# A change to a kernel

A Trainium2 kernel in raw Bass. Each change is traced through the code before it is run; then its result is given, and at the end why.

## The inputs

The reference program's inputs, by name, type and shape:

~~~text
x: float32 [64, 512, 512]
ctx_1024: float32 [64, 77, 512]
L0_xattn_Wq: float32 [512, 16, 32]
L0_xattn_Wk: float32 [512, 4, 32]
L0_xattn_Wv: float32 [512, 4, 32]
L0_xattn_Wo: float32 [32, 512]
L0_ffn_weight: float32 [512, 512]
L0_ffn_bias: float32 [512]
~~~

## The kernel

This version passes the check below. Parts that the changes do not touch are left out, as marked.

~~~python
from contextlib import ExitStack
import numpy as np
import concourse.bass as bass
from concourse import mybir
B, S, E = 64, 512, 512
CTX = 77
HEADS, GROUPS, D = 4, 4, 32
HD = HEADS * D
P = 128
EC = E // P
TPB = S // P
NP_ = B * TPB // 2
NT = B * TPB
SC = HEADS * CTX
VC = D + 2
CHUNKS = 3
CR = -(-SC // CHUNKS)
STARTS = [c * CR if (c + 1) * CR <= SC else SC - CR for c in range(CHUNKS)]
CROWS = B * CTX
CT = CROWS // P
CLAST = CROWS - CT * P
XS = 4
UN = 2 * XS
GRP = NP_ // UN
SLOTS = 16
KEPT = SLOTS
RING = SLOTS // XS
ZEROED = 5
BR = 9
CHEAD = 16
CTAIL = (CT - 6) // 4 * 4
PROJ, SCORE, VALUE, HEAD, RESID, STAT, RSTD = range(7)
EPS = 1e-5
MAGIC = float(12582912 + 0x6600)
HALF_OFFSET = 1536.0
ROPE_BASE = 10000.0
def segments():
    out = []
    for c, start in enumerate(STARTS):
        for h in range(HEADS):
            lo, hi = max(c * CR, CTX * h), min(start + CR, CTX * (h + 1))
            if lo < hi:
                out.append((c, lo - start, hi - lo, h, lo - CTX * h))
    return out
def build(nc, x, ctx_in, wq, wk, wv, wo, fw, fb, ident_d, qcos_d, qsin_d, kcos_d, ksin_d, out):
    F32, F32R = mybir.dt.float32, mybir.dt.float32r
    F16, BF16 = mybir.dt.float16, mybir.dt.bfloat16
    ALU, ACT, AX = mybir.AluOpType, mybir.ActivationFunctionType, mybir.AxisListType
    SEGS = segments()
    K_DMAS, V_DMAS = HEADS, len(SEGS)
# ... lines 51 to 54 left out
    with stack:
        def sb(name, shape, dt=F32):
            return stack.enter_context(nc.sbuf_tensor(name, shape, dt))
        def pb(name):
            return stack.enter_context(nc.psum_tensor(name, [P, 512], F32))
        def sem(name):
            return stack.enter_context(nc.semaphore(name))
        k_scr = nc.dram_tensor("k_scr", (P, 2, CROWS), F32, kind="Internal").ap()
        v_scr = nc.dram_tensor("v_scr", (CROWS, HEADS, VC), F32, kind="Internal").ap()
        x_sb = sb("x_sb", [P, XS, TPB, E])
        with nc.sbuf_tensor("wkv_parts", [P, 2, EC, 2 * HD], F32R) as wkv_r, \
                nc.sbuf_tensor("cT_parts", [P, 2, 2, EC, P], F32R) as cT_parts:
            pass
        PARTS = 2 * EC * 2 * HD + 2 * 2 * EC * P
        x1_sb = sb("x1_sb", [P, SLOTS * TPB * E])
        xT_sb = sb("xT_sb", [P, 2, EC, P])
# ... lines 71 to 97 left out
        rs2 = sb("rs2", [P, NT])
        cols = sb("cols", [P, 8])
        row_sb = sb("row_sb", [1, P + 2])
        ident = sb("ident", [P, P])
        ident16 = sb("ident16", [P, P], F16)
        ones_sb = sb("ones_sb", [P, P])
        qcos = sb("qcos", [P, TPB, D])
        qsin = sb("qsin", [P, TPB, D])
        wqs = sb("wqs", [P, EC, HD])
        wst = sb("wst", [P, E], F32R)
        wbar = sb("wbar", [P, D])
        wT = sb("wT", [P, EC, E], F16)
        bones = sb("bones", [BR, P], BF16)
        brow = sb("brow", [BR, E], BF16)
        rcol = sb("rcol", [BR, 8])
        a16 = sb("a16", [BR, 1], BF16)
        at = [PARTS]
        def early(*shape):
            n = int(np.prod(shape))
            v = x1_sb[:, at[0]:at[0] + n]
            at[0] += n
            names = "abcd"[:len(shape)]
            return v.rearrange(f"p ({' '.join(names)}) -> p {' '.join(names)}",
                               **{k: s for k, s in zip(names, shape)})
        wq_m = early(HD)
        wq_sb = early(EC, HEADS, GROUPS, D)
        wkv = early(EC, 2, HD)
        kcos = early(CT + 1, D)
# ... lines 126 to 128 left out
        ks_sb = early(2, HD)
        ka_sb = early(2, HD)
        kb_sb = early(2, HD)
        kr_sb = early(2, HD)
        kT_sb = early(2, 2, P)
        kT_r = kT_sb.bitcast(F32R)
        v_sb = early(4, HEADS, VC)
        vw_sb = early(2, HEADS, D)
        wo4 = early(E)
        woc = early(E)
        wo_m = early(1)
        wo_t = early(D)
        fbias = early(E)[0:BR, :]
        bpart16 = early(E // 2).bitcast(BF16)[0:BR, :]
        fw_sb = early(EC, E)
        fneg = early(EC, E)
        fpos = early(EC, E)
        w16 = early(EC, E // 2).bitcast(F16)
        assert at[0] <= SLOTS * TPB * E
        qm_sb = x_sb[:, 3, :, :].rearrange("p (a b) e -> p a b e", a=2)
        q16T_sb = x_sb[:, 0, :, :].bitcast(F16).rearrange("p a (t c r) -> p (a t) c r", t=2, c=EC)
        u_sb = x_sb[:, 1, :, :]
        st_a = x_sb[:, 2, 0, 0:NT]
        bank = [pb(f"bank{n}") for n in range(8)]
        ident_in, ktable_in, qtable_in = sem("ident_in"), sem("ktable_in"), sem("qtable_in")
        wq_in, wkv_in, wo_in, fw_in, fb_in = (sem(n) for n in ("wq_in", "wkv_in", "wo_in", "fw_in", "fb_in"))
        c_in = [sem(f"c_in{n}") for n in range(4)]
        k_out = [sem(f"k_out{n}") for n in range(2)]
        v_out = [sem(f"v_out{n}") for n in range(4)]
        x_in = [sem(f"x_in{n}") for n in range(XS)]
        k_in = [sem(f"k_in{n}") for n in range(2)]
        v_in = [sem(f"v_in{n}") for n in range(2)]
        x1_out = [sem(f"x1_out{n}") for n in range(XS)]
        x1_in = [sem(f"x1_in{n}") for n in range(XS)]
        y_out = [sem(f"y_out{n}") for n in range(XS)]
        zeroed = sem("zeroed")
# ... lines 165 to 174 left out
        xT_done_t, xT_copied_t, q_done, q_copied = (
            sem(n) for n in ("xT_done_t", "xT_copied_t", "q_done", "q_copied"))
        rope_mul, qr_ready, qT_done, qT_copied = (
            sem(n) for n in ("rope_mul", "qr_ready", "qT_done", "qT_copied"))
        sc_done_t, mx_ready, sub_done_t, exp_done_t = (
            sem(n) for n in ("sc_done_t", "mx_ready", "sub_done_t", "exp_done_t"))
        pT_done_t, pT_copied_t, pv_done, pv_copied = (
            sem(n) for n in ("pT_done_t", "pT_copied_t", "pv_done", "pv_copied"))
        rinv_ready, o_part, o_ready, ost_ready, wq_mean, wq_centred = (
            sem(n) for n in ("rinv_ready", "o_part", "o_ready", "ost_ready", "wq_mean", "wq_centred"))
        wq_summed = sem("wq_summed")
        oT_done, oT_copied, y_done_t, added_t, sq_done, amax_done = (
            sem(n) for n in ("oT_done", "oT_copied", "y_done_t", "added_t", "sq_done", "amax_done"))
        bn_step, mv_ready, mean_ready = sem("bn_step"), sem("mv_ready"), sem("mean_ready")
        mid, var_ready, rs2_ready, scale_T, scale_row, scale_B, scale_ready, bias_ready = (
            sem(n) for n in ("mid", "var_ready", "rs2_ready", "scale_T", "scale_row", "scale_B",
                             "scale_ready", "bias_ready"))
        quant_01, quant_23, qT2_done, qT2_copied, ffn_done_t, scaled_t, sum_done_t = (
            sem(n) for n in ("quant_01", "quant_23", "qT2_done", "qT2_copied", "ffn_done_t", "scaled_t", "sum_done_t"))
        def at_least(eng, s, n):
            if isinstance(n, int) and n <= 0:
                return
            eng.wait_ge(s, n)
        def steps(eng, step):
            for k in range(UN):
                step(k, k, 0)
            with eng.Fori(1, GRP) as g:
                for k in range(UN):
                    step(g * UN + k, k, g)
            for k in range(RSTD):
                step(NP_ + k, k, GRP)
        def stage(i, k, g, lag):
            if isinstance(i, int) and not 0 <= i - lag < NP_:
                return None
            return i - lag, (k - lag) % UN, g + (k - lag) // UN
        def x1_at(kj, gj, t=None):
            off = (gj % RING) * (UN * 2 * E) + kj * 2 * E
            if t is None:
                return x1_sb[:, bass.ds(off, 2 * E)]
            return x1_sb[:, bass.ds(off + t * E, E)]
        def x1_turn(g, k):
            return ((g + (B - KEPT) // XS) % RING) * (XS * TPB * E) + k * TPB * E
        def stat_of(a, j, t, back):
            return a[:, bass.ds((j - SLOTS if back else j + B - KEPT) * TPB + t, 1)]
        block = stack.enter_context(nc.Block())
        @block.sync
        def _(sp):
            sp.dma_start(ctx_sb[:, 0, :], ctx_rows[0:P, :]).then_inc(c_in[0], 16)
            sp.dma_start(ident[:, :], ident_d).then_inc(ident_in, 16)
            sp.dma_start(wkv[:, :, 0, :], wk.rearrange("(c p) n -> p c n", p=P)).then_inc(wkv_in, 16)
            sp.dma_start(wkv[:, :, 1, :], wv.rearrange("(c p) n -> p c n", p=P)).then_inc(wkv_in, 16)
# ... lines 226 to 232 left out
            def ctx_load(j, n, rows=P):
                sp.wait_ge(cT_done, j + 1)
                sp.dma_start(ctx_sb[0:rows, n, :], ctx_rows[bass.ds((j + 4) * P, rows), :]).then_inc(c_in[n], 16)
            def kv_store(j, n):
                sp.wait_ge(klo_ready, j - 1)
                sp.wait_ge(v_copied, j + 1)
                sp.wait_ge(v_ready, j + 1)
                sp.dma_start(v_scr[bass.ds(j * P, P), :, :], v_sb[:, n, :, :]).then_inc(v_out[n], 16)
                sp.dma_start(k_scr[:, :, bass.ds((j - 2) * P, P)], kT_sb[:, n % 2, :, :])\
                  .then_inc(k_out[n % 2], 16)
            sp.wait_ge(zeroed, ZEROED)
            for n in range(4):
                ctx_load(n, n)
                if n < 2:
                    sp.wait_ge(v_copied, n + 1)
                    sp.wait_ge(v_ready, n + 1)
                    sp.dma_start(v_scr[n * P:n * P + P, :, :], v_sb[:, n, :, :]).then_inc(v_out[n], 16)
                else:
                    kv_store(n, n)
                if n == 0:
                    sp.dma_start(wq_sb.rearrange("p c h g d -> p c (h g d)"),
                                 wq.rearrange("(c p) h g d -> p c (h g d)", p=P)).then_inc(wq_in, 16)
                elif n == 2:
                    sp.dma_start(fw_sb, fw.rearrange("(c p) k -> p c k", p=P)).then_inc(fw_in, 16)
                    sp.dma_start(qcos[:, :, :], qcos_d).then_inc(qtable_in, 16)
                    sp.dma_start(qsin[:, :, :], qsin_d).then_inc(qtable_in, 16)
                    sp.dma_start(fbias, fb.unsqueeze(0).broadcast_to([BR, E])).then_inc(fb_in, 16)
            sp.dma_start(x_sb[:, 0, :, :], xv[0]).then_inc(x_in[0], 16)
            groups = (CT - 4) // 4
            with sp.Fori(1, groups) as g:
                for n in range(4):
                    ctx_load(g * 4 + n, n)
                    kv_store(g * 4 + n, n)
            for j in range(groups * 4, CT + 3):
                if j + 4 <= CT:
                    ctx_load(j, j % 4, P if j + 4 < CT else CLAST)
                if j in (CT - 5, CT - 2):
                    b = 1 + (j == CT - 2)
                    sp.dma_start(x_sb[:, b, :, :], xv[b]).then_inc(x_in[b], 16)
# ... lines 272 to 285 left out
            for k in range(XS):
                sp.sem_inc(x1_out[k], 16 * RING)
            def batch_step(b, k, g, load=True, store=True):
                at_least(sp, added_t, 4 * (b - XS) + 4)
                if load:
                    sp.dma_start(x_sb[:, k, :, :].rearrange("p t e -> p (t e)"),
                                 xv[bass.ds(b, 1)].rearrange("b p t e -> p (b t e)")).then_inc(x_in[k], 16)
                if store:
                    store_x1(b - XS, k, g - 1)
            def store_x1(b, k, g):
                sp.dma_start(ov[bass.ds(b, 1)].rearrange("b p t e -> p (b t e)"),
                             x1_sb[:, bass.ds((g % RING) * (XS * TPB * E) + k * TPB * E, TPB * E)])\
                  .then_inc(x1_out[k], 16)
            def kv_step(b, k):
                at_least(sp, sc_done_t, 4 * (b - 2) + 4)
                for h in range(HEADS):
                    sp.dma_start(k_blk[D * h:D * h + D, k % 2, :, CTX * h:CTX * h + CTX],
                                 k_scr[D * h:D * h + D, :, bass.ds(b * CTX, CTX)]).then_inc(k_in[k % 2], 16)
                at_least(sp, pv_done, 2 * (b - 2) + 2)
                for c, r, n, h, a in SEGS:
                    sp.dma_start(v_blk[r:r + n, k % 2, c, h, :], v_scr[bass.ds(b * CTX + a, n), h, :])\
                      .then_inc(v_in[k % 2], 16)
            kv_step(0, 0)
            kv_step(1, 1)
            batch_step(3, 3, 0, store=False)
            kv_step(2, 2)
            kv_step(3, 3)
            with sp.Fori(1, (B - KEPT) // XS + 1) as g:
                for k in range(XS):
                    batch_step(g * XS + k, k, g)
                    kv_step(g * XS + k, k)
            for b in range(B - KEPT + XS, B):
                batch_step(b, b % XS, b // XS, store=False)
                kv_step(b, b % XS)
            def result_out(g, k, b):
                sp.wait_ge(sum_done_t, (g * XS + k) * TPB + TPB)
                sp.dma_start(ov[bass.ds(b, 1)].rearrange("b p t e -> p (b t e)"),
                             x1_sb[:, bass.ds(x1_turn(g, k), TPB * E)]).then_inc(y_out[k], 16)
            def x1_back(g, k):
                sp.wait_ge(y_out[k], (g - RING) * 16 + 16)
                sp.dma_start(x1_sb[:, bass.ds(x1_turn(g, k), TPB * E)],
                             ov[bass.ds(g * XS + k - SLOTS, 1)].rearrange("b p t e -> p (b t e)"))\
                  .then_inc(x1_in[k], 16)
            for k in range(XS):
                sp.wait_ge(x1_out[k], 16 * RING + 16 * ((B - KEPT) // XS))
            LAG = 2
            for j in range(SLOTS):
# ... lines 333 to 349 left out
        def _(pool):
            pool.memset(ones_sb[:, :], 1.0).then_inc(zeroed, 1)
            pool.memset(v_sb[:, :, :, D + 1:D + 2], 1.0).then_inc(zeroed, 1)
            pool.memset(k_blk[:, :, :, :], 0.0).then_inc(zeroed, 1)
# ... lines 354 to 356 left out
            def swapped(ap):
                return ap.rearrange("p (a b) -> p a b", b=2)[:, :, ::-1]
            def ctx_step(j, n, rows=P):
                pool.wait_ge(k_copied, j + 1)
                at_least(pool, kr_ready, j - 1)
                for table, dst in ((kcos, ka_sb), (ksin, kb_sb)):
                    row = table[0:rows, bass.ds(j, 1), :]
                    pool.tensor_tensor(dst[0:rows, n, :].rearrange("p (h d) -> p h d", h=HEADS),
                                       ks_sb[0:rows, n, :].rearrange("p (h d) -> p h d", h=HEADS),
                                       row.broadcast_to([rows, HEADS, D]), ALU.mult).then_inc(k_mul, 1)
                at_least(pool, kT_done, j - 1)
                pool.wait_ge(k_mul, 2 * j + 2)
                pool.tensor_tensor(kr_sb[0:rows, n, :].rearrange("p (a b) -> p a b", b=2),
                                   ka_sb[0:rows, n, :].rearrange("p (a b) -> p a b", b=2),
                                   swapped(kb_sb[0:rows, n, :]), ALU.add).then_inc(kr_ready, 1)
            pool.wait_ge(ktable_in, 32)
            ctx_step(0, 0)
# ... lines 374 to 380 left out
            def step(i, k, g):
                proj, score, value, head, resid, stat, rstd = (stage(i, k, g, lag) for lag in range(RSTD + 1))
                if rstd:
                    j, kj, gj = rstd
                    pool.wait_ge(var_ready, j + 1)
                    pool.tensor_tensor(rs2[:, bass.ds(2 * j, 2)], ve2_sb[:, kj % 2, :], mhalf[:, :], ALU.pow)\
                        .then_inc(rs2_ready, 1)
                if head:
                    j, kj, gj = head
                    pool.wait_ge(rinv_ready, j + 1)
                    pool.tensor_tensor(pw_sb[:, :, :, :].rearrange("p t h d -> p (t h) d"),
                                       pv_sb[:, :, :, 0:D + 1].rearrange("p t h d -> p (t h) d"),
                                       rinv_sb[:, :, :].rearrange("p t h -> p (t h)").unsqueeze(2)
                                       .broadcast_to([P, 2 * HEADS, D + 1]), ALU.mult).then_inc(o_part, 1)
                    pool.wait_ge(o_part, 2 * j + 1)
                    pool.tensor_tensor(pw2_sb[:, :, :, :], pw_sb[:, :, 0:2, :], pw_sb[:, :, 2:4, :],
                                       ALU.add).then_inc(o_part, 1)
                if score:
                    j, kj, gj = score
# ... lines 400 to 402 left out
                if head:
                    j, kj, gj = head
                    pool.wait_ge(o_part, 2 * j + 2)
                    pool.tensor_tensor(o_sb[:, :, :], pw2_sb[:, :, 0, :], pw2_sb[:, :, 1, :],
                                       ALU.add).then_inc(o_ready, 1)
                    at_least(pool, oT_done, j)
                    pool.tensor_tensor(ost_sb[:, :, :, 0, :],
                                       pw2_sb[:, :, 0, 0:D].unsqueeze(2).broadcast_to([P, 2, 2, D]),
                                       pw2_sb[:, :, 1, 0:D].unsqueeze(2).broadcast_to([P, 2, 2, D]),
                                       ALU.add).then_inc(o_ready, 1)
                    pool.wait_ge(o_ready, 2 * j + 2)
                    pool.tensor_tensor(ost_sb[:, :, :, 1, :],
                                       o_sb[:, :, 0:D].unsqueeze(2).broadcast_to([P, 2, 2, D]),
                                       ost_sb[:, :, :, 0, :].bitcast(F32), ALU.subtract).then_inc(ost_ready, 1)
                    pool.tensor_tensor(mean1[:, bass.ds(2 * j, 2)], o_sb[:, :, D], negm[:, kj, :],
                                       ALU.subtract).then_inc(mean_ready, 1)
                if proj:
                    j, kj, gj = proj
                    at_least(pool, qT_done, j)
                    pool.wait_ge(q_copied, j + 1)
                    half = slice(2 * (kj % 2), 2 * (kj % 2) + 2)
                    for table, dst in ((qcos, qa_sb), (qsin, qb_sb)):
                        pool.tensor_tensor(dst[:, :].rearrange("p (t h d) -> p t h d", t=2, h=HEADS),
                                           q_sb[:, :].rearrange("p (t h d) -> p t h d", t=2, h=HEADS),
                                           table[:, half, :].unsqueeze(2).broadcast_to([P, 2, HEADS, D]),
                                           ALU.mult).then_inc(rope_mul, 1)
                    pool.wait_ge(rope_mul, 2 * j + 2)
                    pool.tensor_tensor(qa_sb[:, :].rearrange("p (a b) -> p a b", b=2),
                                       qa_sb[:, :].rearrange("p (a b) -> p a b", b=2),
                                       swapped(qb_sb[:, :]), ALU.add).then_inc(qr_ready, 1)
            steps(pool, step)
        @block.scalar
        def _(act):
            act.wait_ge(wkv_in, 32)
            act.activation(wkv_r[:, 0, :, :], wkv.rearrange("p c a n -> p c (a n)"), ACT.Copy).then_inc(whi_ready, 1)
            def ctx_step(j, m, rows=P):
                act.wait_ge(cT_done, j + 1)
                at_least(act, kv_done, j - 1)
                act.activation(cT_r[m][:, 0, :, 0:rows],
                               bank[m][:, :].rearrange("p (c r) -> p c r", c=EC)[:, :, 0:rows],
                               ACT.Copy).then_inc(cT_copied, 1)
            def ctx_late(j, n, g, rows=P):
                m = n % 2
                act.wait_ge(kv_done, j + 1)
                at_least(act, k_mul, 2 * (j - 1))
                act.activation(ks_sb[0:rows, m, :], bank[2 + m][0:rows, 0:HD], ACT.Copy).then_inc(k_copied, 1)
                at_least(act, v_out[n], 16 * g)
                act.activation(v_sb[0:rows, n, :, 0:D],
                               bank[2 + m][0:rows, HD:2 * HD].rearrange("p (h d) -> p h d", h=HEADS),
                               ACT.Copy).then_inc(v_copied, 1)
            def keys_out(j, m, g, rows=P):
                act.wait_ge(kT_done, j + 1)
                at_least(act, k_out[m], 16 * g)
                act.activation(kT_r[:, m, 0, 0:rows], bank[4 + m][:, 0:rows], ACT.Copy).then_inc(kT_copied, 1)
# ... lines 457 to 541 left out
            def quantise(g, k, back):
                j = g * XS + k
                if back:
                    act.wait_ge(x1_in[k], (g - RING) * 16 + 16)
                at_least(act, qT2_done, 2 * j - 1)
                for t in range(2):
                    act.activation(qm_sb[:, 0, t, :], x1_sb[:, bass.ds(x1_turn(g, k) + t * E, E)], ACT.Copy,
                                   bias=MAGIC, scale=stat_of(rs2, j, t, back)).then_inc(quant_01, 1)
            def scale_out(g, k, back):
                j = g * XS + k
                for t in range(TPB):
                    act.wait_ge(ffn_done_t, 4 * j + t + 1)
                    at_least(act, sum_done_t, 4 * j + t - 3)
                    act.activation(u_sb[:, t, :], bank[4 + t][:, :], ACT.Identity,
                                   bias=stat_of(mean1, j, t, back), scale=cols[:, 6:7]).then_inc(scaled_t, 1)
# ... lines 557 to 569 left out
        def _(dve):
            done = [0]
            def then(ins):
                done[0] += 1
                ins.then_inc(prep, 1)
                dve.wait_ge(prep, done[0])
            dve.wait_ge(whi_ready, 1)
            dve.tensor_tensor(wkv_r[:, 1, :, :], wkv.rearrange("p c a n -> p c (a n)"), wkv_r[:, 0, :, :].bitcast(F32),
                              ALU.subtract).then_inc(wlo_ready, 1)
            def low_ctx(j, m, rows=P):
                dve.wait_ge(cT_copied, j + 1)
                dve.tensor_tensor(cT_r[m][:, 1, :, 0:rows],
                                  bank[m][:, :].rearrange("p (c r) -> p c r", c=EC)[:, :, 0:rows],
                                  cT_r[m][:, 0, :, 0:rows].bitcast(F32), ALU.subtract).then_inc(clo_ready, 1)
            low_ctx(0, 0)
            low_ctx(1, 1)
# ... lines 586 to 588 left out
            dve.wait_ge(ident_in, 16)
            dve.tensor_scalar(wo_t[0:D, 0:D], ident[0:D, 0:D], wo_m[0:D, 0:1], None, ALU.mult).then_inc(wo_ready, 1)
            then(dve.tensor_scalar(woc[:, :], wo4[:, :], 1.0 / HEADS, wo_m[:, 0:1], ALU.mult, ALU.subtract))
            then(dve.tensor_copy(wst[:, :], woc[:, :]))
# ... lines 593 to 596 left out
            def ctx_step(j, n, g, rows=P):
                dve.wait_ge(v_copied, j + 1)
                dve.tensor_tensor(vw_sb[0:rows, n % 2, :, :], v_sb[0:rows, n, :, 0:D],
                                  wbar[0:rows, :].unsqueeze(1).broadcast_to([rows, HEADS, D]),
                                  ALU.mult).then_inc(kv_read, 1)
                at_least(dve, v_out[n], 16 * g)
                dve.wait_ge(kv_read, j + 1)
                dve.tensor_reduce(v_sb[0:rows, n, :, D:D + 1].rearrange("p h a -> p (h a)"),
                                  vw_sb[0:rows, n % 2, :, :], AX.X, ALU.add).then_inc(v_ready, 1)
            def low_keys(j, n, rows=P):
                dve.wait_ge(kT_copied, j + 1)
                dve.tensor_tensor(kT_r[:, n, 1, 0:rows], bank[4 + n][:, 0:rows], kT_sb[:, n, 0, 0:rows],
                                  ALU.subtract).then_inc(klo_ready, 1)
            wq_groups = [wq_sb[:, :, :, g, :].rearrange("p c h d -> p (c h) d") for g in range(GROUPS)]
            wq_sum = wqs[:, :, :].rearrange("p c (h d) -> p (c h) d", h=HEADS)
            for j in range(CHEAD):
# ... lines 613 to 616 left out
                    low_keys(j - 2, j % 2)
                if j == 5:
                    dve.wait_ge(wq_in, 16)
                    then(dve.tensor_tensor(wq_sum, wq_groups[0], wq_groups[1], ALU.add))
                elif j == 6:
                    then(dve.tensor_tensor(wq_sum, wq_sum, wq_groups[2], ALU.add))
                elif j == 7:
                    dve.tensor_tensor(wq_sum, wq_sum, wq_groups[3], ALU.add).then_inc(wq_summed, 1)
                elif j == 8:
                    dve.wait_ge(fw_in, 16)
                    dve.tensor_reduce(cols[:, 0:1], fw_sb.rearrange("p c k -> p (c k)"), AX.X, ALU.add,
                                      apply_absolute_value=True).then_inc(fsum_ready, 1)
                elif j == 9:
                    then(dve.tensor_reduce(rcol[:, 0:3], ident[0:BR, 0:BR].rearrange("p (a b) -> p a b", a=3),
                                           AX.X, ALU.add))
                    then(dve.tensor_reduce(rcol[:, 3:6], ident[0:BR, 0:BR].rearrange("p (a b) -> p b a", a=3),
                                           AX.X, ALU.add))
                    dve.wait_ge(fb_in, 16)
                    then(dve.tensor_copy(bpart16, fbias))
                elif j == 10:
                    then(dve.tensor_scalar(brow[:, :], bpart16, rcol[:, 3:4], None, ALU.mult))
                    then(dve.tensor_tensor(fbias, fbias, bpart16, ALU.subtract))
                elif j == 11:
                    then(dve.tensor_copy(bpart16, fbias))
                    then(dve.scalar_tensor_tensor(out=brow[:, :], in0=bpart16, scalar=rcol[:, 4:5], in1=brow[:, :],
                                                  op0=ALU.mult, op1=ALU.add))
                elif j == 12:
                    then(dve.tensor_tensor(fbias, fbias, bpart16, ALU.subtract))
                    then(dve.scalar_tensor_tensor(out=brow[:, :], in0=fbias, scalar=rcol[:, 5:6], in1=brow[:, :],
                                                  op0=ALU.mult, op1=ALU.add))
                elif j == 13:
                    then(dve.tensor_copy(ident16[:, :], ident[:, :]))
            with dve.Fori(CHEAD // 4, CTAIL // 4) as g:
                for n in range(4):
                    low_ctx(g * 4 + n + 1, (n + 1) % 2)
                    ctx_step(g * 4 + n, n, g)
                    low_keys(g * 4 + n - 2, n % 2)
            for j in range(CTAIL, CT + 3):
                if j < CT:
                    low_ctx(j + 1, (j + 1) % 2, P if j + 1 < CT else CLAST)
                if j <= CT:
                    ctx_step(j, j % 4, j // 4, P if j < CT else CLAST)
# ... lines 659 to 661 left out
                if o == 0:
# ... lines 663 to 665 left out
                    dve.tensor_tensor(wqs[:, :, :], wqs[:, :, :], wq_m[:, :].unsqueeze(1).broadcast_to([P, EC, HD]),
                                      ALU.subtract).then_inc(wq_centred, 1)
                    then(dve.tensor_scalar(cols[:, 1:2], bank[6][:, HD:HD + 1], 1.0 / (E * E), None, ALU.mult))
                    dve.tensor_scalar(cols[:, 2:3], cols[:, 1:2], 0.5, None, ALU.mult).then_inc(prep, 1)
                    done[0] += 1
                    then(dve.tensor_scalar(cols[:, 3:4], cols[:, 1:2], -0.5, None, ALU.mult))
                if 1 <= o <= EC:
# ... lines 673 to 675 left out
                    then(dve.tensor_scalar(fneg[:, o - 1, :], fw_sb[:, o - 1, :], cols[:, 3:4], None, ALU.is_lt))
                    dve.tensor_tensor(w16[:, o - 1, :], fpos[:, o - 1, :], fneg[:, o - 1, :], ALU.subtract).then_inc(f_tern, 1)
            def step(i, k, g):
                proj, score, value, head, resid, stat, rstd = (stage(i, k, g, lag) for lag in range(RSTD + 1))
                if rstd:
                    j, kj, gj = rstd
                    if not resid:
                        dve.wait_ge(rs2_ready, j - 1)
                    dve.wait_ge(sq_done, 2 * j + 2)
                    dve.tensor_scalar(ve2_sb[:, kj % 2, :], ssq[:, bass.ds(2 * j, 2)], 1.0 / E, EPS, ALU.mult, ALU.add)\
                       .then_inc(var_ready, 1)
                if proj:
                    j, kj, gj = proj
                    dve.wait_ge(x_in[kj // 2], gj * 16 + 16)
                    dve.bn_stats(bn_sb[:, 0, :], x_sb[:, kj // 2, 2 * (kj % 2), :]).then_inc(bn_step, 1)
                if head:
                    j, kj, gj = head
                    dve.wait_ge(pv_copied, j + 1)
                    dve.reciprocal(rinv_sb[:, :, :], pv_sb[:, :, :, D + 1]).then_inc(rinv_ready, 1)
                if proj:
                    j, kj, gj = proj
# ... lines 697 to 710 left out
                if score:
# ... lines 712 to 716 left out
                    dve.tensor_tensor(qT_sb[:, 1, :], bank[3][:, 0:2 * P], qT_sb[:, 0, :].bitcast(F32),
                                      ALU.subtract).then_inc(qlo_ready, 1)
                if proj:
                    j, kj, gj = proj
# ... lines 721 to 725 left out
                if resid:
# ... lines 727 to 730 left out
                    for t in range(2):
                        dve.scalar_tensor_tensor(out=x1_at(kj, gj, t), in0=x_sb[:, kj // 2, 2 * (kj % 2) + t, :],
                                                 scalar=negm[:, kj, t:t + 1], in1=bank[t][:, :],
                                                 op0=ALU.add, op1=ALU.add).then_inc(added_t, 1)
                if score:
                    j, kj, gj = score
                    at_least(dve, pT_done_t, 2 * (j - 2) + 2)
                    dve.wait_ge(sc_done_t, 2 * j + 2)
                    for t in range(2):
                        dve.tensor_reduce(mx_sb[:, t, :], bank[4 + t][:, 0:SC].rearrange("p (h a) -> p h a", h=HEADS),
                                          AX.X, ALU.max).then_inc(mx_ready, 1)
                    for t in range(2):
                        dve.wait_ge(mx_ready, 2 * j + t + 1)
                        dve.tensor_tensor(e_sb[:, kj % 2, t, :].rearrange("p (h a) -> p h a", h=HEADS),
                                          bank[4 + t][:, 0:SC].rearrange("p (h a) -> p h a", h=HEADS),
                                          mx_sb[:, t, :].unsqueeze(2).broadcast_to([P, HEADS, CTX]),
                                          ALU.subtract).then_inc(sub_done_t, 1)
            steps(dve, step)
            done[0] = 0
            def mids(ins):
                done[0] += 1
                ins.then_inc(mid, 1)
                dve.wait_ge(mid, done[0])
            dve.wait_ge(amax_done, NP_)
            dve.wait_ge(rs2_ready, NP_)
            mids(dve.tensor_tensor(st_a, amax[:, :], rs2[:, :], ALU.mult))
            dve.tensor_reduce(cols[:, 2:3], st_a, AX.X, ALU.max).then_inc(scale_T, 1)
            dve.wait_ge(scale_row, 1)
            dve.tensor_reduce(row_sb[0:1, 0:1], bank[0][0:1, 0:P], AX.X, ALU.max).then_inc(scale_B, 1)
            dve.wait_ge(scale_row, 2)
            mids(dve.tensor_scalar(cols[:, 4:5], bank[1][:, 0:1], 1.0 / 127.0, None, ALU.mult))
            dve.tensor_tensor(cols[:, 6:7], cols[:, 1:2], cols[:, 4:5], ALU.mult).then_inc(mid, 1)
            done[0] += 1
            mids(dve.reciprocal(cols[:, 5:6], cols[:, 4:5]))
            dve.tensor_scalar(cols[:, 6:7], cols[:, 6:7], 1e-30, None, ALU.max).then_inc(mid, 1)
            done[0] += 1
            dve.tensor_scalar(rs2[:, :], rs2[:, :], cols[:, 5:6], None, ALU.mult).then_inc(scale_ready, 1)
            dve.wait_ge(mid, done[0])
            a, a1, a2, part, row = (cols[0:BR, 3:4], rcol[:, 6:7], rcol[:, 7:8], a16[:, :], rcol[:, 3:4])
            mids(dve.reciprocal(a, cols[0:BR, 6:7]))
            mids(dve.tensor_copy(part, a))
            mids(dve.tensor_tensor(a1, a, part, ALU.subtract))
            mids(dve.tensor_scalar(row, part, rcol[:, 0:1], None, ALU.mult))
            mids(dve.tensor_copy(part, a1))
            mids(dve.tensor_tensor(a2, a1, part, ALU.subtract))
            mids(dve.scalar_tensor_tensor(out=row, in0=part, scalar=rcol[:, 1:2], in1=row,
                                          op0=ALU.mult, op1=ALU.add))
            mids(dve.scalar_tensor_tensor(out=row, in0=a2, scalar=rcol[:, 2:3], in1=row,
                                          op0=ALU.mult, op1=ALU.add))
            dve.tensor_scalar(bones[:, :], ones_sb[0:BR, :], row, None, ALU.mult).then_inc(bias_ready, 1)
            def unoffset(j, m):
                dve.wait_ge(qT2_done, 2 * j + m + 1)
                at_least(dve, ffn_done_t, 4 * j + 2 * m - 2)
                dve.tensor_scalar(q16T_sb[:, 2 * m:2 * m + 2, :, :],
                                  bank[m][:, :].bitcast(F16).rearrange("p (t c r) -> p t c r", t=2, c=EC),
                                  -HALF_OFFSET, None, ALU.add).then_inc(qT2_copied, 1)
            def add(g, k, t):
                dve.wait_ge(scaled_t, (g * XS + k) * TPB + t + 1)
                x1_tile = x1_sb[:, bass.ds(x1_turn(g, k) + t * E, E)]
                dve.tensor_tensor(x1_tile, x1_tile, u_sb[:, t, :], ALU.add).then_inc(sum_done_t, 1)
            def quantise(g, k, back):
                j = g * XS + k
                if back:
                    dve.wait_ge(x1_in[k], (g - RING) * 16 + 16)
                at_least(dve, qT2_done, 2 * j)
                for t in range(2):
                    dve.tensor_scalar(qm_sb[:, 1, t, :], x1_sb[:, bass.ds(x1_turn(g, k) + (2 + t) * E, E)],
                                      stat_of(rs2, j, 2 + t, back), MAGIC, ALU.mult, ALU.add).then_inc(quant_23, 1)
            def turn(g, k, back):
                j = g * XS + k
                left = B - j if isinstance(j, int) else B
                for m in range(2):
                    if left > 1:
                        unoffset(j + 1, m)
                    if m == 1 and left > 2:
                        quantise(g + (k + 2) // XS, (k + 2) % XS, back)
                    for t in range(2):
                        add(g, k, 2 * m + t)
# ... lines 809 to 820 left out
        def _(pe):
            pe.wait_ge(ident_in, 16)
            def ctx_T(j, n, g, rows=P):
                pe.wait_ge(c_in[n], g * 16 + 16)
                at_least(pe, clo_ready, j - 1)
                for c in range(EC):
                    last = pe.transpose(bank[n % 2][:, c * P:c * P + rows],
                                        ctx_sb[0:rows, n, c * P:(c + 1) * P], ident[0:rows, 0:rows])
                last.then_inc(cT_done, 1)
            def ctx_kv(j, n, rows=P):
                m = n % 2
                at_least(pe, v_copied, j - 1)
                pe.wait_ge(clo_ready, j + 1)
                for n, (a, b) in enumerate(((0, 1), (1, 0), (0, 0))):
                    for c in range(EC):
                        last = pe.matmul(bank[2 + m][0:rows, 0:2 * HD], cT_r[m][:, a, c, 0:rows], wkv_r[:, b, c, :],
                                         start=n == 0 and c == 0, stop=n == 2 and c == EC - 1)
                last.then_inc(kv_done, 1)
            def ctx_kT(j, n, rows=P):
                m = n % 2
                pe.wait_ge(kr_ready, j + 1)
                at_least(pe, klo_ready, j - 1)
                pe.transpose(bank[4 + m][:, 0:rows], kr_sb[0:rows, m, :], ident[0:rows, 0:rows])\
                  .then_inc(kT_done, 1)
# ... lines 845 to 889 left out
            def step(i, k, g):
# ... lines 891 to 937 left out
                if value:
# ... lines 939 to 941 left out
                    for t in range(2):
                        for c, start in enumerate(STARTS):
                            last = pe.transpose(bank[6 + t][0:CR, c * P:(c + 1) * P],
                                                e_sb[:, kj % 2, t, start:start + CR], ident[:, :])
                        last.then_inc(pT_done_t, 1)
                if score:
                    j, kj, gj = score
# ... lines 949 to 953 left out
                    for t in range(2):
                        for n, (a, b) in enumerate(((0, 1), (1, 0), (0, 0))):
                            last = pe.matmul(bank[4 + t][:, 0:SC], qT_sb[:, a, t * P:(t + 1) * P],
                                             k_blk[:, slot, b, :].bitcast(F32R), start=n == 0, stop=n == 2)
                        last.then_inc(sc_done_t, 1)
                if value:
                    j, kj, gj = value
# ... lines 961 to 963 left out
                    for t in range(2):
                        pe.wait_ge(pT_copied_t, 2 * j + t + 1)
                        for c in range(CHUNKS):
                            last = pe.matmul(bank[6][:, t * HEADS * VC:(t + 1) * HEADS * VC],
                                             pT_sb[0:CR, t, c * P:(c + 1) * P],
                                             v_blk[0:CR, slot, c, :, :].rearrange("p h d -> p (h d)"),
                                             start=c == 0, stop=c == CHUNKS - 1)
                    last.then_inc(pv_done, 1)
            steps(pe, step)
            pe.wait_ge(scale_T, 1)
            pe.matmul(bank[0][0:1, 0:P], cols[:, 2:3], ident[:, :], start=True, stop=True).then_inc(scale_row, 1)
            pe.wait_ge(scale_B, 1)
            pe.matmul(bank[1][:, 0:1], ones_sb[0:1, :], row_sb[0:1, 0:1], start=True, stop=True)\
              .then_inc(scale_row, 1)
            def q_T(j, m):
                pe.wait_ge(quant_23 if m else quant_01, 2 * j + 2)
                at_least(pe, qT2_copied, 2 * j + m - 1)
                for t in range(2):
                    for c in range(EC):
                        q16 = qm_sb[:, m, t, c * P:(c + 1) * P].bitcast(F16)
                        at0 = (t * E + c * P) // 2
                        last = pe.transpose(bank[m][:, at0:at0 + P // 2].bitcast(F16), q16[:, ::2], ident16[:, :])
                last.then_inc(qT2_done, 1)
            def ffn(j, t):
                pe.wait_ge(qT2_copied, 2 * j + t // 2 + 1)
                at_least(pe, scaled_t, 4 * j + t - 3)
                pe.matmul(bank[4 + t][:, :], bones[:, :], brow[:, :], start=True, stop=False)
                for c in range(EC):
                    last = pe.matmul(bank[4 + t][:, :], q16T_sb[:, t, c, :], wT[:, c, :], start=False,
                                     stop=c == EC - 1)
                last.then_inc(ffn_done_t, 1)
            q_T(0, 0)
            q_T(0, 1)
            pe.wait_ge(bias_ready, 1)
            def batch(j, more=True):
                for m in range(2):
                    for t in range(2):
                        ffn(j, 2 * m + t)
                    if more:
                        q_T(j + 1, m)
            batch(0)
            with pe.Fori(1, B - 1) as j:
                batch(j)
            batch(B - 1, False)
def kernel(**inputs):
    import concourse.bacc as bacc
# ... lines 1010 to 1013 left out
    def tables(pos):
        ang = pos.astype(f)[..., None] * inv
        c, s = np.cos(ang), np.sin(ang)
        return (np.ascontiguousarray(np.repeat(c, 2, axis=-1), f),
                np.ascontiguousarray(np.stack([s, -s], axis=-1).reshape(*pos.shape, D), f))
# ... lines 1019 to 1035 left out
    aps = [nc.dram_tensor(n, a.shape, mybir.dt.from_np(a.dtype), kind="ExternalInput").ap()
           for n, a in arrays.items()]
    out = nc.dram_tensor("out_y", (B, S, E), mybir.dt.float32, kind="ExternalOutput").ap()
# ... lines 1039 to 1042 left out
~~~

## The check

Each version is built for the chip and then run in the instruction-level simulator with its race detector on. The run must end, and the outputs must be finite and agree with the reference within bounds. A version can fail by a data race, a semaphore race, a deadlock, NaN or inf, wrong values, a read of memory that it has not written, or a refusal by the build. The simulator fills memory that was never written with NaN and refuses most reads of bytes that still belong to an earlier tile.

## Change 1, to the kernel above

~~~diff
--- before.py
+++ after.py
@@ -26,7 +26,6 @@
 KEPT = SLOTS
 RING = SLOTS // XS
 ZEROED = 5
-BR = 9
 CHEAD = 16
 CTAIL = (CT - 6) // 4 * 4
 PROJ, SCORE, VALUE, HEAD, RESID, STAT, RSTD = range(7)
@@ -107,10 +106,6 @@
         wst = sb("wst", [P, E], F32R)
         wbar = sb("wbar", [P, D])
         wT = sb("wT", [P, EC, E], F16)
-        bones = sb("bones", [BR, P], BF16)
-        brow = sb("brow", [BR, E], BF16)
-        rcol = sb("rcol", [BR, 8])
-        a16 = sb("a16", [BR, 1], BF16)
         at = [PARTS]
         def early(*shape):
             n = int(np.prod(shape))
@@ -138,8 +133,6 @@
         woc = early(E)
         wo_m = early(1)
         wo_t = early(D)
-        fbias = early(E)[0:BR, :]
-        bpart16 = early(E // 2).bitcast(BF16)[0:BR, :]
         fw_sb = early(EC, E)
         fneg = early(EC, E)
         fpos = early(EC, E)
@@ -149,6 +142,7 @@
         q16T_sb = x_sb[:, 0, :, :].bitcast(F16).rearrange("p a (t c r) -> p (a t) c r", t=2, c=EC)
         u_sb = x_sb[:, 1, :, :]
         st_a = x_sb[:, 2, 0, 0:NT]
+        bias_sb = xT_sb[:, 0, :, :].rearrange("p c r -> p (c r)")
         bank = [pb(f"bank{n}") for n in range(8)]
         ident_in, ktable_in, qtable_in = sem("ident_in"), sem("ktable_in"), sem("qtable_in")
         wq_in, wkv_in, wo_in, fw_in, fb_in = (sem(n) for n in ("wq_in", "wkv_in", "wo_in", "fw_in", "fb_in"))
@@ -186,11 +180,12 @@
         oT_done, oT_copied, y_done_t, added_t, sq_done, amax_done = (
             sem(n) for n in ("oT_done", "oT_copied", "y_done_t", "added_t", "sq_done", "amax_done"))
         bn_step, mv_ready, mean_ready = sem("bn_step"), sem("mv_ready"), sem("mean_ready")
-        mid, var_ready, rs2_ready, scale_T, scale_row, scale_B, scale_ready, bias_ready = (
+        mid, var_ready, rs2_ready, scale_T, scale_row, scale_B, scale_ready = (
             sem(n) for n in ("mid", "var_ready", "rs2_ready", "scale_T", "scale_row", "scale_B",
-                             "scale_ready", "bias_ready"))
-        quant_01, quant_23, qT2_done, qT2_copied, ffn_done_t, scaled_t, sum_done_t = (
-            sem(n) for n in ("quant_01", "quant_23", "qT2_done", "qT2_copied", "ffn_done_t", "scaled_t", "sum_done_t"))
+                             "scale_ready"))
+        quant_01, quant_23, qT2_done, qT2_copied, ffn_done_t, scaled_t, sum_done_t, biased = (
+            sem(n) for n in ("quant_01", "quant_23", "qT2_done", "qT2_copied", "ffn_done_t", "scaled_t", "sum_done_t",
+                             "biased"))
         def at_least(eng, s, n):
             if isinstance(n, int) and n <= 0:
                 return
@@ -256,7 +251,6 @@
                     sp.dma_start(fw_sb, fw.rearrange("(c p) k -> p c k", p=P)).then_inc(fw_in, 16)
                     sp.dma_start(qcos[:, :, :], qcos_d).then_inc(qtable_in, 16)
                     sp.dma_start(qsin[:, :, :], qsin_d).then_inc(qtable_in, 16)
-                    sp.dma_start(fbias, fb.unsqueeze(0).broadcast_to([BR, E])).then_inc(fb_in, 16)
             sp.dma_start(x_sb[:, 0, :, :], xv[0]).then_inc(x_in[0], 16)
             groups = (CT - 4) // 4
             with sp.Fori(1, groups) as g:
@@ -317,6 +311,8 @@
             for b in range(B - KEPT + XS, B):
                 batch_step(b, b % XS, b // XS, store=False)
                 kv_step(b, b % XS)
+            sp.wait_ge(q_done, NP_)
+            sp.dma_start(bias_sb, fb.unsqueeze(0).broadcast_to([P, E])).then_inc(fb_in, 16)
             def result_out(g, k, b):
                 sp.wait_ge(sum_done_t, (g * XS + k) * TPB + TPB)
                 sp.dma_start(ov[bass.ds(b, 1)].rearrange("b p t e -> p (b t e)"),
@@ -431,6 +427,19 @@
                                        qa_sb[:, :].rearrange("p (a b) -> p a b", b=2),
                                        swapped(qb_sb[:, :]), ALU.add).then_inc(qr_ready, 1)
             steps(pool, step)
+            pool.wait_ge(fb_in, 16)
+            def add_bias(g, k):
+                j = g * XS + k
+                for m, read in enumerate((quant_01, quant_23)):
+                    pool.wait_ge(read, 2 * j + 2)
+                    half = x1_sb[:, bass.ds(x1_turn(g, k) + 2 * m * E, 2 * E)].rearrange("p (t e) -> p t e", t=2)
+                    pool.tensor_tensor(half, half, bias_sb.unsqueeze(1).broadcast_to([P, 2, E]),
+                                       ALU.add).then_inc(biased, 1)
+            for k in range(XS):
+                add_bias(0, k)
+            with pool.Fori(1, B // XS) as g:
+                for k in range(XS):
+                    add_bias(g, k)
         @block.scalar
         def _(act):
             act.wait_ge(wkv_in, 32)
@@ -626,24 +635,6 @@
                     dve.wait_ge(fw_in, 16)
                     dve.tensor_reduce(cols[:, 0:1], fw_sb.rearrange("p c k -> p (c k)"), AX.X, ALU.add,
                                       apply_absolute_value=True).then_inc(fsum_ready, 1)
-                elif j == 9:
-                    then(dve.tensor_reduce(rcol[:, 0:3], ident[0:BR, 0:BR].rearrange("p (a b) -> p a b", a=3),
-                                           AX.X, ALU.add))
-                    then(dve.tensor_reduce(rcol[:, 3:6], ident[0:BR, 0:BR].rearrange("p (a b) -> p b a", a=3),
-                                           AX.X, ALU.add))
-                    dve.wait_ge(fb_in, 16)
-                    then(dve.tensor_copy(bpart16, fbias))
-                elif j == 10:
-                    then(dve.tensor_scalar(brow[:, :], bpart16, rcol[:, 3:4], None, ALU.mult))
-                    then(dve.tensor_tensor(fbias, fbias, bpart16, ALU.subtract))
-                elif j == 11:
-                    then(dve.tensor_copy(bpart16, fbias))
-                    then(dve.scalar_tensor_tensor(out=brow[:, :], in0=bpart16, scalar=rcol[:, 4:5], in1=brow[:, :],
-                                                  op0=ALU.mult, op1=ALU.add))
-                elif j == 12:
-                    then(dve.tensor_tensor(fbias, fbias, bpart16, ALU.subtract))
-                    then(dve.scalar_tensor_tensor(out=brow[:, :], in0=fbias, scalar=rcol[:, 5:6], in1=brow[:, :],
-                                                  op0=ALU.mult, op1=ALU.add))
                 elif j == 13:
                     then(dve.tensor_copy(ident16[:, :], ident[:, :]))
             with dve.Fori(CHEAD // 4, CTAIL // 4) as g:
@@ -766,18 +757,6 @@
             done[0] += 1
             dve.tensor_scalar(rs2[:, :], rs2[:, :], cols[:, 5:6], None, ALU.mult).then_inc(scale_ready, 1)
             dve.wait_ge(mid, done[0])
-            a, a1, a2, part, row = (cols[0:BR, 3:4], rcol[:, 6:7], rcol[:, 7:8], a16[:, :], rcol[:, 3:4])
-            mids(dve.reciprocal(a, cols[0:BR, 6:7]))
-            mids(dve.tensor_copy(part, a))
-            mids(dve.tensor_tensor(a1, a, part, ALU.subtract))
-            mids(dve.tensor_scalar(row, part, rcol[:, 0:1], None, ALU.mult))
-            mids(dve.tensor_copy(part, a1))
-            mids(dve.tensor_tensor(a2, a1, part, ALU.subtract))
-            mids(dve.scalar_tensor_tensor(out=row, in0=part, scalar=rcol[:, 1:2], in1=row,
-                                          op0=ALU.mult, op1=ALU.add))
-            mids(dve.scalar_tensor_tensor(out=row, in0=a2, scalar=rcol[:, 2:3], in1=row,
-                                          op0=ALU.mult, op1=ALU.add))
-            dve.tensor_scalar(bones[:, :], ones_sb[0:BR, :], row, None, ALU.mult).then_inc(bias_ready, 1)
             def unoffset(j, m):
                 dve.wait_ge(qT2_done, 2 * j + m + 1)
                 at_least(dve, ffn_done_t, 4 * j + 2 * m - 2)
@@ -785,7 +764,9 @@
                                   bank[m][:, :].bitcast(F16).rearrange("p (t c r) -> p t c r", t=2, c=EC),
                                   -HALF_OFFSET, None, ALU.add).then_inc(qT2_copied, 1)
             def add(g, k, t):
-                dve.wait_ge(scaled_t, (g * XS + k) * TPB + t + 1)
+                j = g * XS + k
+                dve.wait_ge(biased, 2 * j + t // 2 + 1)
+                dve.wait_ge(scaled_t, j * TPB + t + 1)
                 x1_tile = x1_sb[:, bass.ds(x1_turn(g, k) + t * E, E)]
                 dve.tensor_tensor(x1_tile, x1_tile, u_sb[:, t, :], ALU.add).then_inc(sum_done_t, 1)
             def quantise(g, k, back):
@@ -987,14 +968,12 @@
             def ffn(j, t):
                 pe.wait_ge(qT2_copied, 2 * j + t // 2 + 1)
                 at_least(pe, scaled_t, 4 * j + t - 3)
-                pe.matmul(bank[4 + t][:, :], bones[:, :], brow[:, :], start=True, stop=False)
                 for c in range(EC):
-                    last = pe.matmul(bank[4 + t][:, :], q16T_sb[:, t, c, :], wT[:, c, :], start=False,
+                    last = pe.matmul(bank[4 + t][:, :], q16T_sb[:, t, c, :], wT[:, c, :], start=c == 0,
                                      stop=c == EC - 1)
                 last.then_inc(ffn_done_t, 1)
             q_T(0, 0)
             q_T(0, 1)
-            pe.wait_ge(bias_ready, 1)
             def batch(j, more=True):
                 for m in range(2):
                     for t in range(2):
~~~

### Trace

1. Hunks in order.
 - `BR` goes; so do `bones`, `brow`, `rcol`, `a16` in SBUF.
 - The early regions `fbias` and `bpart16` go, so `fw_sb`, `fneg`, `fpos`, `w16` move down inside `x1_sb`.
 - `bias_sb` is a view of `xT_sb[:, 0]`, 512 fp32 per partition.
 - Semaphore `bias_ready` goes, `biased` arrives.
 - The SP load of `fbias` goes; a load of `bias_sb` is issued after `sp.wait_ge(q_done, NP_)`, incrementing `fb_in`.
 - Pool gains `add_bias` after `steps`, in place on `x1_sb`.
 - DVE loses the j == 9..12 bias split and the reciprocal chain ending in `bones`; `add` gains a wait on `biased`.
 - PE loses the `bones`/`brow` matmul, `start` becomes `c == 0`, and the wait on `bias_ready` goes.

2. Moved early regions. The removed words are 512 + 256 = 768 per partition, so `fw_sb` and its followers start 768 words lower. `wo_m = early(1)` already made the start odd in words, and 768 is even, so 4-byte alignment is unchanged for the fp16 bitcast of `w16`. Could an x1 write now meet a live reader? Every printed DVE use of `fw_sb`, `fneg` and `fpos` stands before `steps(dve, step)`, on the queue that writes x1. The PE readers of `w16` are left out. The first x1 writes go to low offsets (batch 0 at words 0 to 2047), while `w16` lies above word 15000 by the printed shapes alone, several batches later. Nothing printed puts a reader in the way.

3. The new load. `bias_sb` covers `xT_sb[:, 0]`. Who still reads or writes those bytes? They feed the projection matmuls, which `q_done` closes. Is `q_done` once per pair or once per tile? With NP_ = 128, a per-tile count would let the load start after pair 63. The producing line is left out. `xT_done_t` and `sc_done_t` (waited as `2 * j + 2`), counted by tile, carry `_t`, and `pv_done`, without it, is incremented once per pair by a printed line. Pool's `pool.wait_ge(q_copied, j + 1)` counts by pair also. So 128 likely means that the last projection has completed, and matmuls start and complete in program order, as the Trainium skill's TensorE page states. The xT writes precede those matmuls through `xT_copied_t`.

4. Can that SP wait block anything needed by pair 127? All `kv_step` and `batch_step` loads to b = 63 are issued before it. What follows on SP is the result traffic, used only by the second phase. It closes. `fb_in` gets one increment of 16, and its old waiter in j == 9 is deleted with its load.

5. `add_bias` operands. `x1_turn(g, k) + 2 * m * E` with g = 3, k = 3, m = 1 gives 24576 + 6144 + 1024 = 31744, and 1024 more words end at 32768, the size of `x1_sb`. Both inputs and output are SBUF fp32 of [128, 2, 512], legal on GpSimd. No PSUM is touched. `bias_sb` was filled under `fb_in` before the first read.

6. Does the bias land before x1 is quantised? For j = 0, Pool waits `quant_01 >= 2`; ACT increments once for each of tiles 0 and 1. `quant_23 >= 2` covers DVE's reads of tiles 2 and 3. At j = 17 (g = 4, k = 1) the waits are 36, reached only after ACT and DVE have waited for `x1_in[1] >= 16` and read the slot. So the reload of the slot is ordered before the Pool write through the same chain. At j = 63 the wait is 128. `Fori(1, 16)` gives j = 4..63, with 0..3 unrolled: 64 batches. Amax and square reads come before `scale_ready`, hence before any quantise by ACT.

7. `add`. j = 0: t = 0, 1 wait `biased >= 1`; t = 2, 3 wait 2. j = 17: 35 and 36. Pool increments half 0 then half 1, each on completion of its own instruction, with one incrementing engine. Tile t lies in half t // 2, so the waited half has been written. The store waits `sum_done_t`, after both writers. The next reload waits on `y_out`.

8. A cycle? DVE `turn(j)` runs `add(j, 0)` before `quantise(j + 2)`. `biased >= 2j + 1` needs Pool past j - 1, thus `quant_23 >= 2j`, and `quant_01 >= 2j + 2`. DVE has already quantised j + 1 in turn j - 1, so the first holds. `scaled_t` for (j, 0) already depends on ACT's quantise of j through `q_T`, `unoffset` and `ffn`. `biased` adds no ACT item beyond it. For t = 2, `quant_23 >= 2j + 2` was met earlier. No cycle.

9. PE. Without the bias matmul the first FFN matmul has `start=c == 0`, clearing the bank's written bits and overwriting; c = 1..3 accumulate. Banks 4..7 hold one group each, and reuse waits `scaled_t >= 4j + t - 3`, as before.

10. Lost order with `bias_ready`. ACT reads `cols[:, 6:7]` in `scale_out`. The last write of it increments `mid`, and `dve.wait_ge(mid, done[0])` remains. Later DVE `unoffset` increments `qT2_copied`, PE waits for it, ACT waits `ffn_done_t`. Ordered.

11. Same-engine read of `rs2`. `dve.tensor_scalar(rs2[:, :], ...).then_inc(scale_ready, 1)` was followed by eight `mids`, each with a wait. Now only `dve.wait_ge(mid, done[0])` follows, and `mid` does not count the rs2 write. DVE's `quantise` takes `stat_of(rs2, ...)` as a per-partition scalar. The Trainium skill's VectorE page warns that exactly such a scalar is read stale without a semaphore. Is there a wait on `scale_ready` before DVE's first `quantise`? The opening calls are left out after `turn`. If the first call is `unoffset`, `qT2_done` orders it through ACT; if it is `quantise`, a `scale_ready` wait decides. This stays open, not a shown fault.

12. Removed names and counts. `prep` and `mid` values come from `done[0]`, recomputed in Python, so DVE's own waits follow. No printed wait by another engine on `prep` uses a constant. `ones_sb` is still read by PE for the scale broadcast. SBUF use falls.

13. Values. Before: (q·w + fb/s)·s + mean + x1. Now: (x1 + fb) + (q·w·s + mean). Same sum up to rounding, each tile biased once, and the quantiser input is unbiased in both.

14. Weighing. The riskiest new access is Pool's in-place write of x1 against the quantisers and DVE's add; `pool.wait_ge(read, 2 * j + 2)` and `dve.wait_ge(biased, 2 * j + t // 2 + 1)` close it. The one remaining exposure is the rs2 read of step 11, which would be a data race if the unseen opening has no `scale_ready` wait. The printed lines show no fault, so the forecast is a pass, with a race as the alternative.

Verdict before the run: it passes the check (chance of passing: 69 in 100).

### Result

The version failed with a data race.

~~~text
RaceCondition: Single-core race (core 0)
READ(rs2) without proper synchronization with prior op WRITE(rs2) which is DVE instruction #2242, but this READ is only synchronized with DVE instructions through #2241.
Prior Instruction I-4567 : DVE TensorScalarPtr out=[dt.float32@rs2_set:[[256, 128], [1, 256]]] in=[dt.float32@rs2_set:[[256, 128], [1, 256]], dt.float32@cols_set+5:[[8, 128], [1, 1]]] op0=AluOpType.mult reverse0=False op1=AluOpType.bypass reverse1=False apply_transpose=False is_tensor_scalar_addr=False is_scalar_tensor_tensor=False is_tensor_tensor_scan=False negate_second_output=False  update:S[scale_ready]++1
Current Instruction I-4569 : DVE TensorScalarPtr wait:S[mid]>=5 out=[dt.float32@x_sb_set+7168:[[8192, 128], [1, 512]]] in=[dt.float32@x1_sb_set+1024:[[32768, 128], [1, 512]], dt.float32@rs2_set+194:[[256, 128], [1, 1]], 12609024] op0=AluOpType.mult reverse0=False op1=AluOpType.add reverse1=False apply_transpose=False is_tensor_scalar_addr=False is_scalar_tensor_tensor=False is_tensor_tensor_scan=False negate_second_output=False  update:S[quant_23]++1
~~~

## Trying a fix

Step 11 found this fault. DVE #2242, I-4567, writes `rs2` and increments `scale_ready`; I-4569, the `quant_23` quantiser reading `rs2_set+194`, has only `S[mid]>=5`, which reaches #2241. DVE needs `scale_ready >= 1` before its turns; no other printed recurrence appears.

~~~diff
--- before.py
+++ after.py
@@ -757,4 +757,5 @@
             done[0] += 1
             dve.tensor_scalar(rs2[:, :], rs2[:, :], cols[:, 5:6], None, ALU.mult).then_inc(scale_ready, 1)
+            dve.wait_ge(scale_ready, 1)
             dve.wait_ge(mid, done[0])
             def unoffset(j, m):
~~~

The write of `rs2` is the only printed increment of `scale_ready`, so a count of 1 proves it complete before any DVE quantiser runs. The producer precedes the wait on DVE and its own inputs are already waited for, so no cycle arises. No memory or other count changes. The remaining risk is a second fault that the race hid, in the bias load over `xT_sb` or Pool's writes of `x1_sb`; their printed waits look complete. Chance of passing: 88 in 100.

The patched version passed the check.

The run confirms that `dve.wait_ge(scale_ready, 1)` closes the reported race and that the race hid no second fault that this check finds; the patched version was not run on a chip. The patch cures the fault. It makes DVE wait once for its own `rs2` write, an order that the next reader needs, and gives up no part of the change. The printed code shows no other place to mend.

## Why change 1 failed

The rule comes from the Trainium skill's VectorE page: a same-engine [P, 1] scalar operand written by the instruction just before is read stale with no semaphore between the two, and the automatic DRAIN after every DVE op does not help. That was measured with `tensor_reduce` as producer; this pair was not run on a chip, where it may quantise with an unscaled `rs2`. In the first kernel the eight deleted `mids` stood between write and read, each issued after the write and waiting on its own increment.

The trace in hindsight. Step 11 reached the exact pair, and counted the eight `mids` correctly, but ended with "This stays open, not a shown fault", and step 14 then forecast a pass. They left room for a hidden `scale_ready` wait or a hidden `unoffset` to stand first. The printed code pointed the other way. The deleted chain was the only printed cover for the `rs2` write. DVE's `quantise` for batch 0 has no printed wait that takes effect, because `at_least(dve, qT2_done, 2 * j)` is empty at zero. `turn` quantises only j + 2, so batches 0 and 1 had to be quantised in the opening, and PE's `q_T(0, 1)` needs `quant_23 >= 2` from it. The first kernel had no need of a `scale_ready` wait on DVE, so none was to be presumed. The order of the opening calls, and any wait among them, was unprinted. Step 10 checked `cols[:, 6:7]` against the same remaining wait and was right; the wait covers that write and not the `rs2` write after it.

To carry over. When a block of DVE instructions with waits is deleted, list each write before it whose completion no remaining wait proves, and find what now orders that write with the next DVE read, above all a [P, 1] scalar operand.
